# Reordering the look-ahead projections and transposes, with matching changes to the score wait, the Vector step order and the score/flip interleave

A Trainium2 kernel in raw Bass, reviewed for correctness before it was run.

## The reference

~~~python
import numpy as np
import jax
import jax.numpy as jnp
def _softmax(x, axis=-1):
    return jax.nn.softmax(x, axis=axis)
def _gelu(x):
    return jax.nn.gelu(x, approximate=True)
def _silu(x):
    return jax.nn.silu(x)
def _sigmoid(x):
    return jax.nn.sigmoid(x)
def _layernorm(x, axis=-1, eps=1e-05):
    m = jnp.mean(x, axis=axis, keepdims=True)
    v = jnp.var(x, axis=axis, keepdims=True)
    return (x - m) / jnp.sqrt(v + eps)
def _scatter_add(tgt, idx, src, axis=0):
    return tgt.at[idx].add(src)
def _segment_sum(src, seg, n):
    return jax.ops.segment_sum(src, seg, n)
kernel_name = 'mk_seq_preln_d1_jaxref_r8_45be99'
def setup_inputs(seed: int=0):
    np.random.seed(seed)
    _w = jnp.asarray
    def _L0_attn_setup():
        import jax, jax.numpy as jnp
        import numpy as np
        HIDDEN = 256
        NUM_HEADS = 16
        NUM_KV_HEADS = 4
        HEAD_DIM = 128
        EPS = 1e-06
        B, S = (2, 256)
        def rms_norm(x, weight, eps=EPS):
            var = jnp.mean(jnp.square(x.astype(jnp.float32)), axis=-1, keepdims=True)
            xn = x.astype(jnp.float32) * jax.lax.rsqrt(var + eps)
            return weight * xn
        key = jax.random.key(seed)
        ks = jax.random.split(key, 5)
        sc_in = 1.0 / np.sqrt(HIDDEN)
        sc_o = 1.0 / np.sqrt(NUM_HEADS * HEAD_DIM)
        x = jax.random.normal(ks[0], (B, S, HIDDEN), dtype=jnp.float32)
        Wq = jax.random.normal(ks[1], (HIDDEN, NUM_HEADS * HEAD_DIM), dtype=jnp.float32) * sc_in
        Wk = jax.random.normal(ks[2], (HIDDEN, NUM_KV_HEADS * HEAD_DIM), dtype=jnp.float32) * sc_in
        Wv = jax.random.normal(ks[3], (HIDDEN, NUM_KV_HEADS * HEAD_DIM), dtype=jnp.float32) * sc_in
        Wo = jax.random.normal(ks[4], (NUM_HEADS * HEAD_DIM, HIDDEN), dtype=jnp.float32) * sc_o
        gq = jnp.ones((HEAD_DIM,), dtype=jnp.float32)
        gk = jnp.ones((HEAD_DIM,), dtype=jnp.float32)
        return {'x': x, 'Wq': Wq, 'Wk': Wk, 'Wv': Wv, 'Wo': Wo, 'gq': gq, 'gk': gk}
    _L0_attn_in = _L0_attn_setup()
    def _L0_ffn_setup():
        import jax, jax.numpy as jnp
        import numpy as np
        E, TOPK, H, I, NSH = (8, 2, 256, 640, 2)
        B, S = (2, 128)
        key = jax.random.key(seed)
        ks = jax.random.split(key, 8)
        sc = 0.02
        return {'x': jax.random.normal(ks[0], (B, S, H), dtype=jnp.float32), 'w_router': jax.random.normal(ks[1], (E, H), dtype=jnp.float32), 'wg': jax.random.normal(ks[2], (E, I, H), dtype=jnp.float32) * sc, 'wu': jax.random.normal(ks[3], (E, I, H), dtype=jnp.float32) * sc, 'wd': jax.random.normal(ks[4], (E, H, I), dtype=jnp.float32) * sc, 'sg': jax.random.normal(ks[5], (NSH, I, H), dtype=jnp.float32) * sc, 'su': jax.random.normal(ks[6], (NSH, I, H), dtype=jnp.float32) * sc, 'sd': jax.random.normal(ks[7], (NSH, H, I), dtype=jnp.float32) * sc}
    _L0_ffn_in = _L0_ffn_setup()
    _d = {'L0_attn_x': _L0_attn_in['x'], 'L0_attn_Wq': _L0_attn_in['Wq'], 'L0_attn_Wk': _L0_attn_in['Wk'], 'L0_attn_Wv': _L0_attn_in['Wv'], 'L0_attn_Wo': _L0_attn_in['Wo'], 'L0_attn_gq': _L0_attn_in['gq'], 'L0_attn_gk': _L0_attn_in['gk'], 'L0_ffn_w_router': _L0_ffn_in['w_router'], 'L0_ffn_wg': _L0_ffn_in['wg'], 'L0_ffn_wu': _L0_ffn_in['wu'], 'L0_ffn_wd': _L0_ffn_in['wd'], 'L0_ffn_sg': _L0_ffn_in['sg'], 'L0_ffn_su': _L0_ffn_in['su'], 'L0_ffn_sd': _L0_ffn_in['sd']}
    _x0 = _d['L0_attn_x']
    _d['L0_attn_x'] = jax.random.normal(jax.random.fold_in(jax.random.key(seed), 1), (4, 512, 256), dtype=_x0.dtype)
    del _x0
    return _d
def reference(L0_attn_x, L0_attn_Wq, L0_attn_Wk, L0_attn_Wv, L0_attn_Wo, L0_attn_gq, L0_attn_gk, L0_ffn_w_router, L0_ffn_wg, L0_ffn_wu, L0_ffn_wd, L0_ffn_sg, L0_ffn_su, L0_ffn_sd):
    def _L0_attn_ref(x, Wq, Wk, Wv, Wo, gq, gk):
        import jax, jax.numpy as jnp
        import numpy as np
        HIDDEN = 256
        NUM_HEADS = 16
        NUM_KV_HEADS = 4
        HEAD_DIM = 128
        EPS = 1e-06
        B, S = (2, 256)
        def rms_norm(x, weight, eps=EPS):
            var = jnp.mean(jnp.square(x.astype(jnp.float32)), axis=-1, keepdims=True)
            xn = x.astype(jnp.float32) * jax.lax.rsqrt(var + eps)
            return weight * xn
        Bx, Sx, _ = x.shape
        H, KV, D = (NUM_HEADS, NUM_KV_HEADS, HEAD_DIM)
        q = rms_norm((x @ Wq).reshape(Bx, Sx, H, D), gq)
        k = rms_norm((x @ Wk).reshape(Bx, Sx, KV, D), gk)
        v = (x @ Wv).reshape(Bx, Sx, KV, D)
        n_rep = H // KV
        k = jnp.repeat(k, n_rep, axis=2)
        v = jnp.repeat(v, n_rep, axis=2)
        scale = D ** (-0.5)
        attn = jnp.einsum('bqhd,bkhd->bhqk', q, k) * scale
        causal = jnp.tril(jnp.ones((Sx, Sx), dtype=bool))
        attn = jnp.where(causal, attn, -jnp.inf)
        attn = jax.nn.softmax(attn, axis=-1)
        out = jnp.einsum('bhqk,bkhd->bqhd', attn, v).reshape(Bx, Sx, H * D)
        return out @ Wo
    def _L0_ffn_ref(x, w_router, wg, wu, wd, sg, su, sd):
        import jax, jax.numpy as jnp
        import numpy as np
        E, TOPK, H, I, NSH = (8, 2, 256, 640, 2)
        B, S = (2, 128)
        b, s, h = x.shape
        xt = x.reshape(-1, h)
        T = xt.shape[0]
        logits = jnp.einsum('th,eh->te', xt.astype(jnp.float32), w_router.astype(jnp.float32))
        scores = jax.nn.sigmoid(logits)
        topk_w, topk_i = jax.lax.top_k(scores, TOPK)
        topk_w = topk_w / jnp.sum(topk_w, axis=-1, keepdims=True)
        comb = jnp.zeros((T, E), dtype=xt.dtype)
        comb = comb.at[jnp.arange(T)[:, None], topk_i].add(topk_w.astype(xt.dtype))
        gate = jax.nn.silu(jnp.einsum('th,eih->tei', xt, wg))
        up = jnp.einsum('th,eih->tei', xt, wu)
        expert_out = jnp.einsum('tei,ehi->teh', gate * up, wd)
        out = jnp.einsum('te,teh->th', comb, expert_out)
        sgate = jax.nn.silu(jnp.einsum('th,jih->tji', xt, sg))
        sup = jnp.einsum('th,jih->tji', xt, su)
        out = out + jnp.einsum('tji,jhi->th', sgate * sup, sd)
        return out.reshape(b, s, h)
    x = L0_attn_x
    x = x + _L0_attn_ref(_layernorm(x, axis=-1), L0_attn_Wq, L0_attn_Wk, L0_attn_Wv, L0_attn_Wo, L0_attn_gq, L0_attn_gk)
    x = x + _L0_ffn_ref(_layernorm(x, axis=-1), L0_ffn_w_router, L0_ffn_wg, L0_ffn_wu, L0_ffn_wd, L0_ffn_sg, L0_ffn_su, L0_ffn_sd)
    return x
_drawn_inputs = setup_inputs
def setup_inputs(seed=0):
    import zlib
    import numpy as np
    out = dict(_drawn_inputs(seed))
    spreads = {'L0_attn_gq': (1.0, 0.599), 'L0_attn_gk': (1.0, 0.6)}
    factors = {'L0_ffn_w_router': 3.443, 'L0_ffn_wg': 3.033, 'L0_ffn_wu': 2.998, 'L0_ffn_wd': 2.997}
    for name, (base, spread) in spreads.items():
        noise = np.random.default_rng([zlib.crc32(name.encode()), seed]).standard_normal(out[name].shape)
        drawn = base * np.exp(spread * noise) if base else spread * noise
        out[name] = jnp.asarray(drawn.astype(out[name].dtype))
    for name, factor in factors.items():
        out[name] = (out[name] * factor).astype(out[name].dtype)
    return out
~~~

## The kernel before

This version passed the check below.

Parts that the change does not touch are left out, as marked.

~~~python
import concourse.bass as bass
from concourse import mybir
from contextlib import ExitStack
from math import sqrt
F32 = mybir.dt.float32
F32R = mybir.dt.float32r
ALU = mybir.AluOpType
ACT = mybir.ActivationFunctionType
AX = mybir.AxisListType
P = 128
BATCH, SEQ, HID = 4, 512, 256
HEADS, KV, D = 16, 4, 128
GROUP = HEADS // KV
QT = SEQ // P
KT = HID // P
TILES = BATCH * QT
GW = GROUP * D
STEPS = QT * KV
LAG = 2
RAW = 6
NEG = -1.0e30
def lookahead(i, g):
    if g == 0:
        return ([("V", i, 0)] if i else []) + [("Q", i, 2), ("QT", i, 1)]
    if g == 1:
        return [("XT", i + 1, 0), ("Q", i, 3), ("QT", i, 2)]
    if g == 2:
        return [("WO", i - 1, 0)] + ([] if i else [("V", i, 0)]) + [("K", i + 1, 0), ("Q", i + 1, 0), ("QT", i, 3)]
    return [("KT", i + 1, 0), ("Q", i + 1, 1), ("QT", i + 1, 0)]
FIRST_FILLS = [("XT", 0, 0), ("K", 0, 0), ("Q", 0, 0), ("KT", 0, 0), ("Q", 0, 1), ("QT", 0, 0)]
NFIRST = len(FIRST_FILLS)
HIGH_FILLS = ("XT", "V", "QT", "KT")
def fills_before(u, kinds=("XT", "V", "QT", "KT", "K", "Q", "WO")):
    return sum(kind in kinds for v in range(u) for kind, _, _ in lookahead(v // KV, v % KV))
def flips_before(u):
    return sum(v // KV + 1 for v in range(u))
FILLS, HIGHS, SQUARES, FLIPS = fills_before(STEPS), fills_before(STEPS, HIGH_FILLS), fills_before(STEPS, ("K", "Q")), flips_before(STEPS)
NORMS = 2 * QT
assert FILLS % 2 == 0 and FLIPS % 2 == 0
HIGHS0, SQUARES0, NORMS0 = 3, 3, 1
PEEL = KV
def count(batch, per_batch, within):
    reg, after = batch
    return reg * per_batch + after * per_batch + within
def is_first(batch):
    reg, after = batch
    return isinstance(reg, int) and reg + after == 0
def before_step(batch, u, back):
    reg, after = batch
    if u >= back:
        return batch, u - back
    if is_first(batch):
        return None
    return (reg, after - 1), u - back + STEPS
def all_steps(engine, step):
    for u in range(PEEL):
        step((0, 0), u)
    with engine.Fori(0, BATCH - 1) as b:
        for u in range(PEEL, STEPS):
            step((b, 0), u)
        for u in range(PEEL):
            step((b, 1), u)
    for u in range(PEEL, STEPS):
        step((0, BATCH - 1), u)
def norms_before(u):
    return (u + 1) // 2
def build_attention(nc, x, wq, wk, wv, wo, gq, gk, x_next, x2_dram, x2n_dram, slots_dram, out):
    ctx = ExitStack()
    with ctx:
        def sb(name, shape, dt=F32):
            return ctx.enter_context(nc.sbuf_tensor(name, shape, dt))
        def bank(name):
            return ctx.enter_context(nc.psum_tensor(name, [P, 512], F32))
        def sem(name):
            return ctx.enter_context(nc.semaphore(name))
        def f32(ap):
            return ap.bitcast(F32)
        KV_COLS, ALL_COLS = 2 * KV * D, (2 * KV + HEADS) * D
        w_hi, w_lo = sb("w_hi", [P, KT, ALL_COLS], F32R), sb("w_lo", [P, KT, ALL_COLS], F32R)
        wo_hi, wo_lo = sb("wo_hi", [P, HEADS, HID], F32R), sb("wo_lo", [P, HEADS, HID], F32R)
        kT_hi, kT_lo = sb("kT_hi", [P, KV, SEQ], F32R), sb("kT_lo", [P, KV, SEQ], F32R)
        v_hi, v_lo = sb("v_hi", [P, QT, KV * D], F32R), sb("v_lo", [P, QT, KV * D], F32R)
        x_tok = sb("x_tok", [P, QT, HID])
        xn = sb("xn", [P, HID])
        xnT_hi, xnT_lo = sb("xnT_hi", [P, 2, HID], F32R), sb("xnT_lo", [P, 2, HID], F32R)
        k_tok, kn = sb("k_tok", [P, KV * D]), sb("kn", [P, KV * D])
        q_tok = sb("q_tok", [P, 2, GW])
        squares = sb("squares", [P, 2, GW])
        qT_hi, qT_lo = sb("qT_hi", [P, 2, GW], F32R), sb("qT_lo", [P, 2, GW], F32R)
        probs = sb("probs", [P, LAG + 1, GROUP, SEQ])
        probs_first = sb("probs_first", [P, GROUP, P])
        pT_hi, pT_lo = sb("pT_hi", [P, QT, GW], F32R), sb("pT_lo", [P, QT, GW], F32R)
        oT_hi, oT_lo = sb("oT_hi", [P, HEADS * P], F32R), sb("oT_lo", [P, HEADS * P], F32R)
        rows_out = sb("rows_out", [P, 4 * HID])
        x2, x2n = (rows_out[:, c:c + 2 * HID].rearrange("p (t n) -> p t n", n=HID) for c in (0, 2 * HID))
        ident, mask = sb("ident", [P, P]), sb("mask", [P, SEQ])
        power = sb("power", [P, GROUP])
        gains, gscale = sb("gains", [P, 2]), sb("gscale", [P, 1])
        empty = rows_out[:, 0:BT * WIDE].rearrange("p (a n) -> p a n", a=BT)
        junk = sb("junk", [P, 96])
        stats, mv, mv_eps = sb("stats", [P, 6]), sb("mv", [P, 4]), sb("mv_eps", [P, 2])
        ssq, ssq_eps = sb("ssq", [P, KV + 1, GROUP]), sb("ssq_eps", [P, GROUP])
        rq, rstd = sb("rq", [P, KV + 1, GROUP]), sb("rstd", [P, 2])
        rowmax, nbias = sb("rowmax", [P, STEPS, GROUP]), sb("nbias", [P, STEPS, GROUP])
        rowsum, rinv = sb("rowsum", [P, STEPS, GROUP]), sb("rinv", [P, STEPS, GROUP])
        raw = probs[:, :, :, :].rearrange("p a h s -> p (a h s)").rearrange("p (r c) -> p r c", r=RAW)
        shared = [bank("shared0"), bank("shared1")]
# ... lines 108 to 115 left out
        s_bn, s_var, s_eps, s_rstd, s_xn = sem("s_bn"), sem("s_var"), sem("s_eps"), sem("s_rstd"), sem("s_xn")
        s_fill, s_drain = sem("s_fill"), sem("s_drain")
        s_hi = sem("s_hi")
        s_xnT, s_kT, s_v, s_qT = sem("s_xnT"), sem("s_kT"), sem("s_v"), sem("s_qT")
# ... lines 120 to 126 left out
        CREDIT = 4
        def probs_of(u, h):
            n_keys = (u // KV + 1) * P
            return probs[:, (u - 1) % (LAG + 1), h, 0:n_keys] if u else probs_first[:, h, :]
        block = ctx.enter_context(nc.Block())
        PIECES, POOL_PIECES = 10, (6, 7)
        DVE_PIECES = PIECES - len(POOL_PIECES)
        def raw_slot(n):
            return n if n < RAW else n - PIECES + RAW
        def piece_parts(n):
            if n < 6:
# ... lines 138 to 143 left out
        def _(sp):
# ... lines 145 to 151 left out
            for n in range(PIECES):
# ... lines 153 to 159 left out
                elif n < 6:
                    k, c = n % 2, (n // 2 - 1) * 1024
                    sp.dma_start(slot, wq[k * P:(k + 1) * P, c:c + 1024]).then_inc(s_raw[raw_slot(n)], 32)
                else:
                    h = (n - 6) * 4
                    sp.dma_start(slot.rearrange("p (h n) -> p h n", h=4),
# ... lines 166 to 187 left out
        def _(pool):
# ... lines 189 to 195 left out
            pool.wait_ge(s_const, 6)
            pool.affine_select(out=ident[:, :], in_=ident[:, :], compare_op=ALU.not_equal, fill=1.0,
                               base=0, pattern=[[-1, P]], channel_multiplier=1).then_inc(s_const, 1)
            diagonal = mask[:, SEQ - P:SEQ]
            pool.affine_select(out=diagonal, in_=diagonal, compare_op=ALU.is_ge, fill=NEG,
                               base=0, pattern=[[-1, P]], channel_multiplier=1).then_inc(s_const, 1)
            def layernorm_scale(n):
# ... lines 203 to 214 left out
            with pool.Fori(0, BATCH) as b:
                def small_scales(u):
                    i, g = u // KV, u % KV
                    squares_now = b * SQUARES + SQUARES0 + fills_before(u, ("K", "Q"))
                    if g % 2 == 0:
                        layernorm_scale(b * NORMS + NORMS0 + norms_before(u) + 1)
                    if g == 2:
                        rms_scale(KV, squares_now + 1)
                    rms_scale((g + 2) % KV, squares_now + 1 + (g == 2))
                for u in range(STEPS):
                    if u:
                        small_scales(u - 1)
                    for h in range(GROUP):
                        if h % 2 == 0:
                            pool.wait_ge(s_rinv, b * 2 * STEPS + 2 * u + h // 2 + 1)
                        row = probs_of(u, h)
                        scale = rinv[:, u, h:h + 1].to_broadcast([P, (u // KV + 1) * P])
                        pool.tensor_tensor(row, row, scale, ALU.mult).then_inc(s_probs, 1)
                small_scales(STEPS - 1)
            layernorm_scale(BATCH * NORMS + NORMS0 + 1)
        @block.scalar
        def _(act):
            def split_weights(n):
                act.wait_ge(s_raw[raw_slot(n)], 32 * (n // RAW + 1))
                nc.scalar.activation(piece_parts(n)[0], raw[:, raw_slot(n), :], ACT.Copy).then_inc(s_w_hi, 1)
            def fill(kind, i, g, n, parity):
                src = shared[parity]
                act.wait_ge(s_fill, n + 1)
                if kind == "XT":
                    nc.scalar.activation(xnT_hi[:, i % 2, :], src[:, 0:HID], ACT.Copy).then_inc(s_hi, 1)
                elif kind == "V":
# ... lines 246 to 252 left out
            def square(kind, g, n, squared, parity):
                tok = k_tok[:, :] if kind == "K" else q_tok[:, g % 2, :]
                act.wait_ge(s_drain, n + 1)
                if not isinstance(squared, int) or squared >= 2:
                    act.wait_ge(s_ssq, squared - 1)
# ... lines 258 to 261 left out
            squared = 0
            for n, (kind, i, g) in enumerate(FIRST_FILLS):
                if kind in HIGH_FILLS:
                    fill(kind, i, g, n, n % 2)
                else:
                    square(kind, g, n, squared, squared % 2)
                    squared += 1
                for piece in ((4, 5), (6, 7), (8,), (9,), (), ())[n]:
                    split_weights(piece)
            def exps(batch, u, pair):
                act.wait_ge(s_nbias, count(batch, 2 * STEPS, 2 * u + pair + 1))
                for h in (2 * pair, 2 * pair + 1):
                    row = probs_of(u, h)
# ... lines 275 to 281 left out
            def mixed_hi(batch, u):
                act.wait_ge(s_mixed, count(batch, STEPS, u + 1))
                g = u % KV
                nc.scalar.activation(oT_hi[:, g * GW:(g + 1) * GW], mixed[:, :], ACT.Copy).then_inc(s_oT_hi, 1)
            def step(batch, u):
                mixing = before_step(batch, u, LAG)
                keys = mixing[1] // KV + 1 if mixing else 0
                exps(batch, u, 0)
                for j in range(min(2, keys)):
                    flip_hi(*mixing, j)
                todo = lookahead(u // KV, u % KV)
                if todo[0][0] not in HIGH_FILLS:
                    exps(batch, u, 1)
                for m, (kind, i, g) in enumerate(todo):
                    n = NFIRST + fills_before(u) + m
                    if kind in HIGH_FILLS:
                        fill(kind, i, g, count(batch, FILLS, n), n % 2)
                    if m == 0 and kind in HIGH_FILLS:
                        exps(batch, u, 1)
                for j in range(2, keys):
                    flip_hi(*mixing, j)
                squared = SQUARES0 + fills_before(u, ("K", "Q"))
                for m, (kind, i, g) in enumerate(todo):
                    if kind in ("K", "Q"):
                        square(kind, g, count(batch, FILLS, NFIRST + fills_before(u) + m),
                               count(batch, SQUARES, squared), squared % 2)
                        squared += 1
                if mixing:
                    mixed_hi(*mixing)
            all_steps(act, step)
            for u in range(STEPS - LAG, STEPS):
                for j in range(QT):
                    flip_hi((0, BATCH - 1), u, j)
                mixed_hi((0, BATCH - 1), u)
        @block.vector
        def _(dve):
# ... lines 318 to 348 left out
            def normalise_keys(n_stat, n):
                dve.wait_ge(s_rms, n_stat)
                nc.vector.tensor_tensor(kn[:, :].rearrange("p (g d) -> p g d", d=D),
                                        k_tok[:, :].rearrange("p (g d) -> p g d", d=D),
                                        rq[:, KV, :].unsqueeze(2).to_broadcast([P, KV, D]),
                                        ALU.mult).then_inc(s_kn, 1)
            def fill(kind, i, g, n, parity, hi):
                src = shared[parity]
                if kind in ("K", "Q"):
                    dve.wait_ge(s_fill, n + 1)
                    tok = k_tok[:, :] if kind == "K" else q_tok[:, g % 2, :]
                    nc.vector.tensor_copy(tok, src[:, :]).then_inc(s_drain, 1)
                    return
                dve.wait_ge(s_hi, hi)
                if kind == "XT":
                    low(xnT_lo[:, i % 2, :], src[:, 0:HID], xnT_hi[:, i % 2, :], s_drain)
                elif kind == "V":
                    low(v_lo[:, i, :], src[:, :], v_hi[:, i, :], s_drain)
                elif kind == "QT":
                    low(qT_lo[:, g % 2, :], src[:, :], qT_hi[:, g % 2, :], s_drain)
                elif kind == "KT":
                    s = i % QT * P
                    nc.vector.scalar_tensor_tensor(
                        out=kT_lo[:, :, s:s + P], in0=src[:, :].rearrange("p (g k) -> p g k", g=KV),
                        scalar=gscale[:, 0:1], in1=f32(kT_hi[:, :, s:s + P]),
                        op0=ALU.mult, op1=ALU.subtract).then_inc(s_drain, 1)
            for s_ring in (s_max, s_pT, s_oT):
                dve.sem_inc(s_ring, CREDIT)
# ... lines 377 to 386 left out
            highs, squared = 0, 0
            for n, (kind, i, g) in enumerate(FIRST_FILLS):
                highs += kind in HIGH_FILLS
                fill(kind, i, g, n, n % 2, highs)
                if kind in ("K", "Q"):
                    squared += 1
                    sum_squares(KV if kind == "K" else g, (squared - 1) % 2, squared)
                    if kind == "K":
                        normalise_keys(1, 1)
                if n == 0:
                    split_weights(4)
                    split_weights(5)
            def row_max(batch, u, h):
                n_keys, p = (u // KV + 1) * P, u * GROUP + h
                dve.wait_ge(s_scores, count(batch, GROUP * STEPS, p + 1))
                hold()
                nc.vector.tensor_tensor_reduce(
                    out=probs_of(u, h), in0=scores[p % 3][:, 0:n_keys],
                    in1=mask[:, SEQ - n_keys:SEQ], scale=1.0, scalar=-3.0e38, op0=ALU.add, op1=ALU.max,
                    accum_out=rowmax[:, u, h:h + 1]).then_inc(s_max, 1)
            def exp_bias(batch, u, pair):
                cols = slice(2 * pair, 2 * pair + 2)
                dve.wait_ge(s_max, count(batch, GROUP * STEPS, CREDIT + u * GROUP + 2 * pair + 2))
                if pair == 0:
                    dve.wait_ge(s_rms, count(batch, SQUARES, 2 + u + u // KV))
                nc.vector.scalar_tensor_tensor(
                    out=nbias[:, u, cols], in0=rowmax[:, u, cols], scalar=-1.0,
                    in1=rq[:, u % KV, cols], op0=ALU.mult, op1=ALU.mult).then_inc(s_nbias, 1)
            def row_inverse(batch, u, pair):
                cols = slice(2 * pair, 2 * pair + 2)
                dve.wait_ge(s_exp, count(batch, GROUP * STEPS, u * GROUP + 2 * pair + 2))
                nc.vector.reciprocal(rinv[:, u, cols], rowsum[:, u, cols]).then_inc(s_rinv, 1)
            def flip_low(batch, u, j):
                t = flips_before(u) + j
                dve.wait_ge(s_pT_hi, count(batch, FLIPS, t + 1))
                low(pT_lo[:, j, :], flip[t % 2][:, :], pT_hi[:, j, :], s_pT)
            def mixed_low(batch, u):
                g = u % KV
                dve.wait_ge(s_oT_hi, count(batch, STEPS, u + 1))
                low(oT_lo[:, g * GW:(g + 1) * GW], mixed[:, :], oT_hi[:, g * GW:(g + 1) * GW], s_oT)
            def residual(batch, i, n, parity, norm):
                dve.wait_ge(s_fill, n + 1)
                dve.wait_ge(s_zero, 3 * 16)
                dve.wait_ge(s_stored[i % 2], count(batch, QT * 16, (i // 2 + 1) * 32))
                nc.vector.tensor_tensor(x2[:, i % 2, :], shared[parity][:, 0:HID], x_tok[:, i, :],
                                        ALU.add).then_inc(s_drain, 1)
                dve.wait_ge(s_drain, n + 1)
                hold()
                layernorm_stats(x2[:, i % 2, :], norm)
            def step(batch, u):
                i, g = u // KV, u % KV
                mixing, mixed_ = before_step(batch, u, LAG), before_step(batch, u, LAG + 1)
                keys = mixing[1] // KV + 1 if mixing else 0
                finished = before_step(batch, u, KV)
                norm = NORMS0 + norms_before(u)
                row_max(batch, u, 0)
                row_max(batch, u, 1)
                exp_bias(batch, u, 0)
                if mixed_:
                    mixed_low(*mixed_)
                row_max(batch, u, 2)
                row_max(batch, u, 3)
                exp_bias(batch, u, 1)
                if g == 1:
                    layernorm_apply(xn[:, :], x_tok[:, (i + 1) % QT, :], count(batch, NORMS, norm), s_xn)
                if g == 3:
                    if finished:
                        layernorm_apply(x2n[:, (i - 1) % 2, :], x2[:, (i - 1) % 2, :],
                                        count(batch, NORMS, norm), s_x2n)
                    else:
                        dve.wait_ge(s_rstd, norm)
                    normalise_keys(count(batch, SQUARES, SQUARES0 + fills_before(u, ("K", "Q"))),
                                   count(batch, QT, i + 2))
                row_inverse(batch, u, 0)
                for j in range(min(2, keys)):
                    flip_low(*mixing, j)
                sums, highs = [], HIGHS0 + fills_before(u, HIGH_FILLS)
                squared = SQUARES0 + fills_before(u, ("K", "Q"))
                for m, (kind, ti, tg) in enumerate(lookahead(i, g)):
                    n = NFIRST + fills_before(u) + m
                    at = count(batch, FILLS, n)
                    if kind == "WO" and finished:
                        residual(finished[0], ti % QT, at, n % 2, count(batch, NORMS, norm + 1))
                    elif kind == "WO":
                        dve.wait_ge(s_drain, at)
                        for counted in (s_drain, s_bn, s_var, s_eps):
                            dve.sem_inc(counted, 1)
                    else:
                        highs += kind in HIGH_FILLS
                        fill(kind, ti, tg, at, n % 2, count(batch, HIGHS, highs))
                    if m == 0:
                        row_inverse(batch, u, 1)
                    if kind in ("K", "Q"):
                        squared += 1
                        sums.append((KV if kind == "K" else tg, (squared - 1) % 2, count(batch, SQUARES, squared)))
                for j in range(2, keys):
                    flip_low(*mixing, j)
                for slot, parity, at in sums:
                    sum_squares(slot, parity, at)
                if g == 0:
                    nx = (i + 1) % QT
                    dve.wait_ge(s_x[nx], count(batch, 16, 16 + (16 if i + 1 == QT else 0)))
                    hold()
                    layernorm_stats(x_tok[:, nx, :], count(batch, NORMS, norm + 1))
                if is_first(batch) and u < 2:
                    split_weights(8 + u)
                if is_first(batch) and u == 1:
                    dve.wait_ge(s_wo_lo, len(POOL_PIECES))
            all_steps(dve, step)
            final = (0, BATCH - 1)
            mixed_low(final, STEPS - LAG - 1)
            for u in range(STEPS - LAG, STEPS):
                for j in range(QT):
                    flip_low(final, u, j)
                mixed_low(final, u)
            norm = BATCH * NORMS + NORMS0 + 1
            residual(final, QT - 1, NFIRST + BATCH * FILLS, NFIRST % 2, norm)
            layernorm_apply(x2n[:, (QT - 1) % 2, :], x2[:, (QT - 1) % 2, :], norm, s_x2n)
        @block.tensor
        def _(pe):
            def product(out_, a_hi, a_lo, b_hi, b_lo, first, last):
                nc.tensor.matmul(out_, a_lo, b_hi, start=first, stop=False)
                nc.tensor.matmul(out_, a_hi, b_lo, start=False, stop=False)
                return nc.tensor.matmul(out_, a_hi, b_hi, start=False, stop=last)
            def project(out_, parity, c):
                for k in range(KT):
                    last = product(out_, xnT_hi[:, parity, k * P:(k + 1) * P], xnT_lo[:, parity, k * P:(k + 1) * P],
                                   w_hi[:, k, c:c + 512], w_lo[:, k, c:c + 512], k == 0, k == KT - 1)
                return last
            def turn(out_, src, tiles):
                for j in range(tiles):
                    last = nc.tensor.transpose(out_[:, j * P:(j + 1) * P], src[:, j * P:(j + 1) * P], ident[:, :])
                return last
            def fill(kind, i, g, parity, tile, xt_drained):
                to = shared[parity][:, :]
                if kind == "XT":
                    pe.wait_ge(s_xn, tile)
                    last = turn(to, xn, KT)
                elif kind == "K":
                    pe.wait_ge(s_drain, xt_drained)
                    last = project(to, i % 2, 0)
                elif kind == "V":
                    last = project(to, i % 2, KV * D)
                elif kind == "Q":
                    last = project(to, i % 2, KV_COLS + g * GW)
                elif kind == "KT":
                    pe.wait_ge(s_kn, tile)
                    last = turn(to, kn, KV)
                elif kind == "QT":
                    last = turn(to, q_tok[:, g % 2, :], GROUP)
                last.then_inc(s_fill, 1)
            pe.wait_ge(s_const, 8)
            for n, (kind, i, g) in enumerate(FIRST_FILLS):
                if n >= 2:
                    pe.wait_ge(s_drain, n - 1)
                if kind == "K":
                    pe.wait_ge(s_w_lo, 2)
                if kind == "Q":
                    pe.wait_ge(s_w_lo, 4)
                fill(kind, i, g, n % 2, 1, 1)
            pe.wait_ge(s_w_lo, RAW)
            def scores_of(batch, u, h):
                g = u % KV
                n_keys, p = (u // KV + 1) * P, u * GROUP + h
                to = scores[p % 3][:, 0:n_keys]
                if h == 0:
                    pe.wait_ge(s_drain, count(batch, FILLS, NFIRST + fills_before(u)))
                user = p - 3 if p >= 3 else {0: -1, 1: -3, 2: -2}[p]
                pe.wait_ge(s_max, count(batch, GROUP * STEPS, CREDIT + user + 1))
                cols = slice(h * P, (h + 1) * P)
                product(to, qT_hi[:, g % 2, cols], qT_lo[:, g % 2, cols],
                        kT_hi[:, g, 0:n_keys], kT_lo[:, g, 0:n_keys], True, True).then_inc(s_scores, 1)
            def flip_tile(batch, u, j):
                t = flips_before(u) + j
                if j == 0:
                    pe.wait_ge(s_probs, count(batch, GROUP * STEPS, (u + 1) * GROUP))
                pe.wait_ge(s_pT, count(batch, FLIPS, CREDIT + t - 1))
                for h in range(GROUP):
                    last = nc.tensor.transpose(flip[t % 2][:, h * P:(h + 1) * P],
                                               probs_of(u, h)[:, j * P:(j + 1) * P], ident[:, :])
                last.then_inc(s_flip, 1)
            def mix(batch, u, j):
                i, g = u // KV, u % KV
                if j == 0:
                    pe.wait_ge(s_oT, count(batch, STEPS, CREDIT + u))
                pe.wait_ge(s_pT, count(batch, FLIPS, CREDIT + flips_before(u) + j + 1))
                cols = slice(g * D, (g + 1) * D)
                last = product(mixed[:, :], v_hi[:, j, cols], v_lo[:, j, cols],
                               pT_hi[:, j, :], pT_lo[:, j, :], j == 0, j == i)
                if j == i:
                    last.then_inc(s_mixed, 1)
            def attend(batch, u):
                for j in range(u // KV + 1):
                    if j + 2 <= u // KV:
                        flip_tile(batch, u, j + 2)
                    mix(batch, u, j)
            def project_out(batch, i, n, parity):
                pe.wait_ge(s_drain, n - 1)
                pe.wait_ge(s_oT, count(batch, STEPS, CREDIT + (i + 1) * KV))
                for h in range(HEADS):
                    rows = slice(h * P, (h + 1) * P)
                    last = product(shared[parity][:, 0:HID], oT_hi[:, rows], oT_lo[:, rows],
                                   wo_hi[:, h, :], wo_lo[:, h, :], h == 0, h == HEADS - 1)
                last.then_inc(s_fill, 1)
            def step(batch, u):
                i, g = u // KV, u % KV
                mixing, finished = before_step(batch, u, LAG), before_step(batch, u, KV)
                for h in range(GROUP):
                    scores_of(batch, u, h)
                if mixing:
                    for j in range(min(2, mixing[1] // KV + 1)):
                        flip_tile(*mixing, j)
                for m, (kind, ti, tg) in enumerate(lookahead(i, g)):
                    n = NFIRST + fills_before(u) + m
                    at = count(batch, FILLS, n)
                    if kind == "WO" and finished:
                        project_out(finished[0], ti % QT, at, n % 2)
                    elif kind == "WO":
                        pe.wait_ge(s_fill, at)
                        pe.sem_inc(s_fill, 1)
                    else:
                        pe.wait_ge(s_drain, count(batch, FILLS, n - 1))
                        fill(kind, ti, tg, n % 2, count(batch, QT, ti + 1),
                             count(batch, FILLS, n - 2))
                if mixing:
                    attend(*mixing)
                if is_first(batch) and u == PEEL - 1:
                    pe.wait_ge(s_w_lo, DVE_PIECES)
                    pe.wait_ge(s_wo_lo, len(POOL_PIECES))
            all_steps(pe, step)
            final = (0, BATCH - 1)
            for u in range(STEPS - LAG, STEPS):
                flip_tile(final, u, 0)
                flip_tile(final, u, 1)
                attend(final, u)
            project_out(final, QT - 1, NFIRST + BATCH * FILLS, NFIRST % 2)
EXPERTS, INNER = 8, 640
IT = INNER // P
BT = 2
ROWS = BT * P
PAIRS = [(0, 2), (2, 2), (4, 1)]
PAIR_AT = [0, 2 * KT * 2 * P, 2 * KT * 4 * P]
DOWN_AT = 2 * KT * INNER
WCOLS = DOWN_AT + IT * HID
LAST_AT = WCOLS - HID
PIECE_AT = PAIR_AT + [DOWN_AT, LAST_AT, WCOLS]
PIECES_E = len(PIECE_AT) - 1
META = EXPERTS + 1
WIDE = HID + META
SHARED, SHARED_BLOCKS = 2, BATCH * SEQ // ROWS
TOP = 2
BLOCKS = TOP * BATCH * SEQ // ROWS + EXPERTS - 1
SECOND, ROUTED = SHARED_BLOCKS, SHARED * SHARED_BLOCKS
END = ROUTED + BLOCKS
def pack_experts(gate, up, down):
    import numpy as np
    e = gate.shape[0]
    gT = gate.transpose(0, 2, 1).reshape(e, KT, P, INNER)
    uT = up.transpose(0, 2, 1).reshape(e, KT, P, INNER)
    dT = down.transpose(0, 2, 1).reshape(e, IT, P, HID).transpose(0, 2, 1, 3).reshape(e, P, IT * HID)
    parts = []
    for first, count in PAIRS:
        cols = slice(first * P, (first + count) * P)
        both = np.stack([gT[..., cols], uT[..., cols]], axis=1)
        parts.append(both.transpose(0, 3, 1, 2, 4).reshape(e, P, 2 * KT * count * P))
    return np.ascontiguousarray(np.concatenate(parts + [dT], axis=2))
def build_experts(nc, packed, wr, out, x2_dram, x2n_dram, slots_dram):
    ctx = ExitStack()
    with ctx:
        def sb(name, shape, dt=F32):
            return ctx.enter_context(nc.sbuf_tensor(name, shape, dt))
        def bank(name):
            return ctx.enter_context(nc.psum_tensor(name, [P, 512], F32))
        def sem(name):
            return ctx.enter_context(nc.semaphore(name))
# ... lines 662 to 677 left out
        TE = [P, TILES, EXPERTS]
# ... lines 679 to 697 left out
        QUARTERS, QTILES = 4, TILES // 4
# ... lines 699 to 704 left out
        NTE = TILES * EXPERTS
# ... lines 706 to 725 left out
        NP = len(PAIRS)
        LAST = PIECES_E - 1
# ... lines 728 to 751 left out
        def _(sp):
# ... lines 753 to 759 left out
            def load_rows(at, kind):
                source = slots_dram if kind == 2 else x2n_dram
                sp.dma_start(xb[:, :, :], tiled(source[bass.ds(at * ROWS, ROWS), 0:HID])).then_inc(s_xb, 16)
            def load_residual(at, kind):
                source = out if kind else x2_dram
                sp.dma_start(res[:, :, :], tiled(source[bass.ds(at * ROWS, ROWS), :])).then_inc(s_res, 16)
            def load_meta(at):
# ... lines 767 to 812 left out
        def _(pool):
# ... lines 814 to 821 left out
            pool.wait_ge(s_const, 7)
            pool.affine_select(out=eye[:, :], in_=eye[:, :], compare_op=ALU.not_equal, fill=1.0,
                               base=0, pattern=[[-1, P]], channel_multiplier=1).then_inc(s_const, 1)
            pool.affine_select(out=before[:, :], in_=ones[:, :], compare_op=ALU.is_gt, fill=0.0,
                               base=0, pattern=[[1, P]], channel_multiplier=-1).then_inc(s_const, 1)
            pool.affine_select(out=lower[:, :, :], in_=lower[:, :, :], compare_op=ALU.is_gt, fill=0.0,
                               base=0, pattern=[[1, EXPERTS], [-1, EXPERTS]], channel_multiplier=0
                               ).then_inc(s_const, 1)
# ... lines 830 to 845 left out
        def _(act):
# ... lines 847 to 911 left out
            for kind, first in ((0, 0), (1, SECOND)):
# ... lines 913 to 916 left out
                if kind == 0:
                    act.wait_ge(s_raw[1], 16)
                    nxt = 1
                else:
                    act.wait_ge(s_owner, 1)
                    act.wait_ge(s_resident, EXPERTS * 16)
# ... lines 923 to 929 left out
        def _(dve):
# ... lines 931 to 1020 left out
            EE = [P, EXPERTS, EXPERTS]
# ... lines 1022 to 1042 left out
            def block_owners():
                TB = [P, BLOCKS, EXPERTS]
# ... lines 1045 to 1047 left out
                step(nc.vector.tensor_reduce(owner_f[:, :], table_f[:, :, :], AX.X, ALU.add))
                step(nc.vector.tensor_scalar(owner[:, :], owner_f[:, :], float(EXPERTS - 1), None, ALU.min))
                nc.vector.sem_inc(s_owner, 1)
            turn_low(0, 0)
# ... lines 1052 to 1058 left out
            def results(n, kind, mine):
                dve.wait_ge(s_dn, n + 1)
                if kind < 2:
                    dve.wait_ge(s_res, n * 16 + 16)
                    if not isinstance(n, int) or n:
                        dve.wait_ge(s_stored, n * 16)
                else:
                    dve.wait_ge(s_meta, (n - ROUTED) * 16 + 16)
                for a in range(BT):
                    if kind < 2:
                        nc.vector.tensor_tensor(y[:, a, :], dn[a][:, 0:HID], res[:, a, :], ALU.add
                                                ).then_inc(s_y, 1)
                    else:
                        nc.vector.tensor_scalar(y[:, a, :], dn[a][:, 0:HID], meta[:, a, bass.ds(mine, 1)], None,
                                                ALU.mult).then_inc(s_y, 1)
            def work(n, parity, kind, fresh, swap, more=True, begin_=None, middle=None, last=None):
                split = None if fresh is None and swap is None else splits_before(n)
                if begin_:
                    begin_()
# ... lines 1078 to 1123 left out
        def _(pe):
# ... lines 1125 to 1203 left out
            def work(n, parity, fresh, swap, more=True, ranks=False):
                split = splits_before(n) if fresh or swap else None
                if fresh:
                    pe.wait_ge(s_w, split - LAST + 2)
# ... lines 1208 to 1245 left out
def kernel(**inputs):
# ... lines 1247 to 1254 left out
    def given(name, array):
        arrays[name] = _np.ascontiguousarray(array)
        return nc.dram_tensor(name, arrays[name].shape, f32, kind="ExternalInput").ap()
    def scratch(name, rows, columns=HID):
        return nc.dram_tensor(name, (rows, columns), f32).ap()
# ... lines 1260 to 1267 left out
    out = nc.dram_tensor("out", (tokens + ROWS, HID), f32, kind="ExternalOutput").ap()
# ... lines 1269 to 1274 left out
~~~

## The change

The change moves each step's query transpose `QT` to the front of the look-ahead list, or directly behind `WO` and `V`. The scores of the next step can then start once `QT` and `KT` are drained, without waiting for trailing `Q`, `K` or `XT` fills; `fills_for_scores` computes that shorter count. On the Vector engine the layernorm apply and key normalisation move ahead of the last two row maxima. On the Tensor engine the first probability transpose goes between the third and fourth score products, so it fills the time the fourth product spends waiting for a free bank.

~~~diff
--- before.py
+++ after.py
@@ -20,19 +20,24 @@
 RAW = 6
 NEG = -1.0e30
 def lookahead(i, g):
     if g == 0:
-        return ([("V", i, 0)] if i else []) + [("Q", i, 2), ("QT", i, 1)]
+        return ([("V", i, 0)] if i else []) + [("QT", i, 1), ("Q", i, 2)]
     if g == 1:
-        return [("XT", i + 1, 0), ("Q", i, 3), ("QT", i, 2)]
+        return [("QT", i, 2), ("Q", i, 3), ("XT", i + 1, 0)]
     if g == 2:
-        return [("WO", i - 1, 0)] + ([] if i else [("V", i, 0)]) + [("K", i + 1, 0), ("Q", i + 1, 0), ("QT", i, 3)]
-    return [("KT", i + 1, 0), ("Q", i + 1, 1), ("QT", i + 1, 0)]
-FIRST_FILLS = [("XT", 0, 0), ("K", 0, 0), ("Q", 0, 0), ("KT", 0, 0), ("Q", 0, 1), ("QT", 0, 0)]
+        return [("WO", i - 1, 0)] + ([] if i else [("V", i, 0)]) + [("QT", i, 3), ("K", i + 1, 0), ("Q", i + 1, 0)]
+    return [("QT", i + 1, 0), ("KT", i + 1, 0), ("Q", i + 1, 1)]
+FIRST_FILLS = [("XT", 0, 0), ("K", 0, 0), ("Q", 0, 0), ("QT", 0, 0), ("KT", 0, 0), ("Q", 0, 1)]
 NFIRST = len(FIRST_FILLS)
 HIGH_FILLS = ("XT", "V", "QT", "KT")
 def fills_before(u, kinds=("XT", "V", "QT", "KT", "K", "Q", "WO")):
     return sum(kind in kinds for v in range(u) for kind, _, _ in lookahead(v // KV, v % KV))
+def fills_for_scores(u):
+    v = (u - 1) % STEPS
+    todo = lookahead(v // KV, v % KV)
+    after = min(n for n, fill in enumerate(reversed(todo)) if fill[0] in ("QT", "KT"))
+    return fills_before(u) - after
 def flips_before(u):
     return sum(v // KV + 1 for v in range(u))
 FILLS, HIGHS, SQUARES, FLIPS = fills_before(STEPS), fills_before(STEPS, HIGH_FILLS), fills_before(STEPS, ("K", "Q")), flips_before(STEPS)
 NORMS = 2 * QT
@@ -443,11 +448,8 @@
                 row_max(batch, u, 1)
                 exp_bias(batch, u, 0)
                 if mixed_:
                     mixed_low(*mixed_)
-                row_max(batch, u, 2)
-                row_max(batch, u, 3)
-                exp_bias(batch, u, 1)
                 if g == 1:
                     layernorm_apply(xn[:, :], x_tok[:, (i + 1) % QT, :], count(batch, NORMS, norm), s_xn)
                 if g == 3:
                     if finished:
@@ -456,8 +458,11 @@
                     else:
                         dve.wait_ge(s_rstd, norm)
                     normalise_keys(count(batch, SQUARES, SQUARES0 + fills_before(u, ("K", "Q"))),
                                    count(batch, QT, i + 2))
+                row_max(batch, u, 2)
+                row_max(batch, u, 3)
+                exp_bias(batch, u, 1)
                 row_inverse(batch, u, 0)
                 for j in range(min(2, keys)):
                     flip_low(*mixing, j)
                 sums, highs = [], HIGHS0 + fills_before(u, HIGH_FILLS)
@@ -549,9 +554,9 @@
                 g = u % KV
                 n_keys, p = (u // KV + 1) * P, u * GROUP + h
                 to = scores[p % 3][:, 0:n_keys]
                 if h == 0:
-                    pe.wait_ge(s_drain, count(batch, FILLS, NFIRST + fills_before(u)))
+                    pe.wait_ge(s_drain, count(batch, FILLS, NFIRST + fills_for_scores(u)))
                 user = p - 3 if p >= 3 else {0: -1, 1: -3, 2: -2}[p]
                 pe.wait_ge(s_max, count(batch, GROUP * STEPS, CREDIT + user + 1))
                 cols = slice(h * P, (h + 1) * P)
                 product(to, qT_hi[:, g % 2, cols], qT_lo[:, g % 2, cols],
@@ -590,13 +595,15 @@
                 last.then_inc(s_fill, 1)
             def step(batch, u):
                 i, g = u // KV, u % KV
                 mixing, finished = before_step(batch, u, LAG), before_step(batch, u, KV)
-                for h in range(GROUP):
+                for h in range(GROUP - 1):
                     scores_of(batch, u, h)
                 if mixing:
-                    for j in range(min(2, mixing[1] // KV + 1)):
-                        flip_tile(*mixing, j)
+                    flip_tile(*mixing, 0)
+                scores_of(batch, u, GROUP - 1)
+                if mixing and mixing[1] >= KV:
+                    flip_tile(*mixing, 1)
                 for m, (kind, ti, tg) in enumerate(lookahead(i, g)):
                     n = NFIRST + fills_before(u) + m
                     at = count(batch, FILLS, n)
                     if kind == "WO" and finished:
~~~

## The check

The check is the build for the chip, then a run in the instruction-level simulator with its race detector on. The run must end, and the outputs must be finite and agree with the reference within bounds. The ways it can end:

A. it passes
B. a data race: two accesses to the same memory (SBUF, PSUM or DRAM) that nothing orders, a PSUM bank conflict among them
C. a semaphore race: a wait that different increments can meet, or an increment or clear that is not ordered with a wait and can change what the wait sees
D. deadlock or hang: instructions wait on each other for ever, whether the build finds the cycle, the simulator stops, or the run times out
E. NaN or inf turns up in an output or on the way
F. wrong values: finite, but they differ from the reference by more than the check allows
G. a read of memory that was never written or still holds another tile's data, or an access out of bounds
H. the build refuses the kernel: no space, an operand or instruction that the hardware rules do not allow, or a check of the builder such as low-precision accumulation
I. the chip stops the program with an error

## The review, before the run

The riskiest thing in a reorder is an operand that was ready only because of its distance in the fill list. `QT` on the Tensor engine has no wait of its own: `last = turn(to, q_tok[:, g % 2, :], GROUP)`. It relies on the generic bank-reuse wait. For fill n that is `s_drain >= n-1`, which proves fills 0..n-2 drained. The `Q` fill that feeds `q_tok` must therefore be at n-2 or earlier, or some other wait must cover it.

**Steady state**
- `QT(i,1)` with i > 0 follows `Q(i,1), V(i)`, so its `Q` is at n-2 and is covered. `QT(i,3)` is further away.
- `QT(i,2)` and `QT(i+1,0)` now come directly after their `Q`, at n-1. So does `QT(0,1)` in every batch. The bank wait does not cover them, and neither does `fills_for_scores`, which subtracts the trailing `Q`.
- They are ordered by another route. Before these fills the Tensor engine runs `scores_of(batch, u, GROUP - 1)`, which waits on `s_max` for `row_max(u, 0)`.
- On Vector that `row_max` follows `sum_squares` of the previous step or prologue. `sum_squares` consumes the Scalar square, and the square itself waits `act.wait_ge(s_drain, n + 1)`. Closed.

**Prologue**
- `FIRST_FILLS` is now XT(0), K(1), Q0(2), QT0(3), KT(4), Q1(5). The loop on `pe` is unchanged: `if n >= 2: pe.wait_ge(s_drain, n - 1)`.
- For QT0, n = 3, so the wait is `s_drain >= 2`: XT and K drained. Q0 is fill 2, and its copy into `q_tok[:, 0, :]` raises `s_drain` to 3.
- `fill` adds a wait for `XT`, `K` and `KT`, but none for `QT`. No `scores_of` has run yet, so the `s_max` route does not exist.
- The Vector copy waits `s_fill >= 3`, the end of the Q0 products. QT0 follows those products on the Tensor queue, so the transpose and the copy are unordered.
- Vector also runs `sum_squares` for K and `normalise_keys(1, 1)`, with Scalar and Pool round trips, before it reaches Q0. The transpose will almost certainly read `q_tok` first.
- The old list had QT0 at n = 5. It waited for 4 drains, and Q0 was the third.
- This place deserves the least trust. It is an unordered read and write of `q_tok` slot 0, and the bytes read were never written.

**Checked and found safe**
- `fills_for_scores`: the subtraction is 1, 1, 2, 2 for g = 0, 1, 2, 3. At u = 0 it gives -1, so 5 drains, which includes KT(4) and matches the prologue list.
- `K` needs XT: with i > 0 the order is XT, WO, QT, K, so XT is at n-3. `count(batch, FILLS, n - 2)` covers it exactly.
- `V(0)` before `mix` in step 2: the final `Q` fill waits for drains through `QT`, which includes `V`.
- `qT`, `kT` and `q_tok` overwrites: each fill follows that step's scores on the Tensor queue, and `QT(i,g)` precedes `Q(i,g+2)`.
- Counts: `FILLS`, `HIGHS` and `SQUARES` are unchanged. K-before-Q order and the 3, 3, 1 prologue counts hold, and bank parity is still `n % 2`.
- Deadlock: `flip_tile(*mixing, 0)` before score 3 needs `s_probs` of step u-2 and lows finished in step u-1. Neither depends on score 3.
- The earlier `normalise_keys` and `layernorm_apply` wait on Pool's `small_scales(u-1)`. That needs only Vector work of step u-1.
- Scalar's `exps(batch, u, 1)` still runs once on every path and precedes what `row_inverse(batch, u, 1)` needs.
- `mixing[1] >= KV` equals the old two-tile condition.
- Shapes, dtypes and arithmetic are unchanged.

The likeliest report is the race on `q_tok`. The same fault could instead surface as NaN through the transpose or as an unwritten read.

A 4%, B 70%, C 2%, D 3%, E 9%, F 2%, G 9%, H 1%, I 0%

Forecast: B

## The result

The version produced NaN or inf.

~~~text
NonfiniteError: shared1 has 65536 nan elements, 100%
~~~

## The repair

A later version passed the same check. Against the failing version:

~~~diff
--- before.py
+++ after.py
@@ -516,45 +516,46 @@
             def project(out_, parity, c):
                 for k in range(KT):
                     last = product(out_, xnT_hi[:, parity, k * P:(k + 1) * P], xnT_lo[:, parity, k * P:(k + 1) * P],
                                    w_hi[:, k, c:c + 512], w_lo[:, k, c:c + 512], k == 0, k == KT - 1)
                 return last
             def turn(out_, src, tiles):
                 for j in range(tiles):
                     last = nc.tensor.transpose(out_[:, j * P:(j + 1) * P], src[:, j * P:(j + 1) * P], ident[:, :])
                 return last
-            def fill(kind, i, g, parity, tile, xt_drained):
+            def fill(kind, i, g, parity, tile, xt_drained, q_drained):
                 to = shared[parity][:, :]
                 if kind == "XT":
                     pe.wait_ge(s_xn, tile)
                     last = turn(to, xn, KT)
                 elif kind == "K":
                     pe.wait_ge(s_drain, xt_drained)
                     last = project(to, i % 2, 0)
                 elif kind == "V":
                     last = project(to, i % 2, KV * D)
                 elif kind == "Q":
                     last = project(to, i % 2, KV_COLS + g * GW)
                 elif kind == "KT":
                     pe.wait_ge(s_kn, tile)
                     last = turn(to, kn, KV)
                 elif kind == "QT":
+                    pe.wait_ge(s_drain, q_drained)
                     last = turn(to, q_tok[:, g % 2, :], GROUP)
                 last.then_inc(s_fill, 1)
             pe.wait_ge(s_const, 8)
             for n, (kind, i, g) in enumerate(FIRST_FILLS):
                 if n >= 2:
                     pe.wait_ge(s_drain, n - 1)
                 if kind == "K":
                     pe.wait_ge(s_w_lo, 2)
                 if kind == "Q":
                     pe.wait_ge(s_w_lo, 4)
-                fill(kind, i, g, n % 2, 1, 1)
+                fill(kind, i, g, n % 2, 1, 1, 3)
             pe.wait_ge(s_w_lo, RAW)
             def scores_of(batch, u, h):
                 g = u % KV
                 n_keys, p = (u // KV + 1) * P, u * GROUP + h
                 to = scores[p % 3][:, 0:n_keys]
                 if h == 0:
                     pe.wait_ge(s_drain, count(batch, FILLS, NFIRST + fills_for_scores(u)))
                 user = p - 3 if p >= 3 else {0: -1, 1: -3, 2: -2}[p]
                 pe.wait_ge(s_max, count(batch, GROUP * STEPS, CREDIT + user + 1))
@@ -608,19 +609,20 @@
                     at = count(batch, FILLS, n)
                     if kind == "WO" and finished:
                         project_out(finished[0], ti % QT, at, n % 2)
                     elif kind == "WO":
                         pe.wait_ge(s_fill, at)
                         pe.sem_inc(s_fill, 1)
                     else:
                         pe.wait_ge(s_drain, count(batch, FILLS, n - 1))
                         fill(kind, ti, tg, n % 2, count(batch, QT, ti + 1),
-                             count(batch, FILLS, n - 2))
+                             count(batch, FILLS, n - 2),
+                             count(batch, FILLS, n - m))
                 if mixing:
                     attend(*mixing)
                 if is_first(batch) and u == PEEL - 1:
                     pe.wait_ge(s_w_lo, DVE_PIECES)
                     pe.wait_ge(s_wo_lo, len(POOL_PIECES))
             all_steps(pe, step)
             final = (0, BATCH - 1)
             for u in range(STEPS - LAG, STEPS):
                 flip_tile(final, u, 0)
~~~

## Which parts matter

Each of these was run through the same check:

- the repair without its part at lines 541 to 541 (from `last = turn(to, q_tok[:, g % 2, :], GROUP)`) of the failing version: produced NaN or inf, as before

## Why

The fault is in the prologue. The new `FIRST_FILLS` numbers the fills XT 0, K 1, Q0 2, QT0 3, KT 4, Q1 5.

The Tensor engine's prologue loop did not change: `if n >= 2:` then `pe.wait_ge(s_drain, n - 1)`. That wait frees the bank used by fill n-2. For QT0 it asks for `s_drain >= 2`, which XT and K meet. Q0 is fill 2, and its copy is what brings `s_drain` to 3. In the old order QT0 was fill 5 and waited for 4 drains, so Q0's copy was covered by position alone.

The failing `fill` has no operand wait in its `QT` branch. It goes straight to `last = turn(to, q_tok[:, g % 2, :], GROUP)`.

Nothing orders the two engines here; the order of events read from the two queues, and borne out by the NaN, is this.

- The Tensor engine runs the Q0 products, passes the wait for 2 drains and transposes `q_tok[:, 0, :]`.
- The Vector engine drains XT, splits two weight pieces, copies K and raises `s_drain` to 2. Before it reaches Q0's copy it still has the K call of `sum_squares` and `normalise_keys(1, 1)`, which waits on `s_rms`.

The transpose therefore reads slot 0 before anything has been written there. The simulator fills such memory with NaN.

The message fits this fill. QT0 writes `shared[n % 2]` with n = 3, which is `shared1`. Four transposes of 128 columns on 128 partitions give 4 × 128 × 128 = 65536 elements, the whole bank. The other first use of a slot is QT(0,1), the first look-ahead fill of step 0. That is n = 6, so it would have gone to `shared0`.

The cure is the added line `pe.wait_ge(s_drain, q_drained)` in the `QT` branch. In the prologue `q_drained` is 3, so Q0's copy has completed before the transpose starts. This is a true ordering of writer and reader, not a silenced check. The repair without its part at that line produced NaN or inf as before, so the wait is needed. The new parameter and the two call arguments only carry its value.

In the loop the value is `count(batch, FILLS, n - m)`. Since n = NFIRST + `fills_before(u)` + m, this asks that every fill of earlier steps is drained. Each QT's source Q belongs to the step before or, for QT(0,1) of the first batch, to the prologue, so this covers it. It is stricter than the bank wait only where QT is first in its list (m = 0), equal at m = 1 and weaker at m = 2.

The repair leaves `fills_for_scores`, the Vector reorder and the score/flip interleave as they were, and the version passed. They did not cause this failure.

The evidence does not settle two things. No run gave the prologue the value 3 while leaving the loop without its wait, so whether the loop needs one is open (not run). It is also not shown whether the race detector would have reported the same pair of accesses had the NaN not come first.

## On a chip

Yes, it would do harm on a chip. The code orders the transpose and the copy by nothing, and the Trainium skill's page "Trainium Architecture — The Big Picture" calls unsynchronised access to one memory by parallel engines a real hazard. Where the transpose comes first, as the two queues make likely, the first query tile of group 0 would be built from whatever `q_tok` slot 0 held, probably as wrong scores rather than an error; no chip run is shown.

## The review in hindsight

The review named the cause exactly: QT0 at n = 3 waits for `s_drain >= 2` while Q0 is fill 2, and the `QT` branch has no wait of its own. The deciding step was to test the unchanged prologue wait against the new numbering, and to see that the `s_max` route cannot help before any scores have run.

It chose another letter, B, and gave E 9%. Its own text already pointed to E. It said the transpose "will almost certainly read `q_tok` first" and that "the bytes read were never written". In a simulator that fills unwritten memory with NaN, a transpose of such bytes puts NaN in the bank at once. The review did name NaN through the transpose as another way the fault could surface, but judged that the race would be reported ahead of it.

A smaller point is the word "Closed" for the steady state. It leans on `sum_squares` waiting for the Scalar square, and that body is among the lines left out. No run tests that claim, and the repair adds a loop wait all the same.

## What to carry to other kernels

When a list of pipelined operations is reordered, recompute for each consumer which producers its existing wait covers, with numbers, and do the prologue separately from the loop. A wait that frees a bank protects an operand only as long as the producer happens to sit far enough back in the list. Give each operand its own wait, as the repair does for `QT`. When an unordered transpose on the Tensor engine hits a buffer's first use in a simulator that fills unwritten memory with NaN, the first report may be NaN at the next result and not a race.
